# A change to a kernel

A Trainium2 kernel in Tile. Each change is traced through the code before it is run; then its result is given, and at the end why.

## The inputs

From the reference program:

~~~python
kernel_name = 'mk_flamingo_gated_d2_seqx_r8_10b4d6'
~~~

The reference program's inputs, by name, type and shape:

~~~text
x: float32 [4, 256, 256]
ctx_1024: float32 [4, 1601, 128]
mask_BxS2_bf1: bool [4, 1601]
g_xattn: float32 [2]
g_ffn: float32 [2]
L0_xattn_Wq: float32 [256, 256]
L0_xattn_bq: float32 [256]
L0_xattn_Wk: float32 [128, 256]
L0_xattn_bk: float32 [256]
L0_xattn_Wv: float32 [128, 256]
L0_xattn_bv: float32 [256]
L0_xattn_Wkv_dca: float32 [128, 512]
L0_xattn_bkv_dca: float32 [512]
L0_xattn_qn_w: float32 [16]
L0_xattn_qn_b: float32 [16]
L0_xattn_kn_w: float32 [16]
L0_xattn_kn_b: float32 [16]
L0_xattn_kn_dca_w: float32 [16]
L0_xattn_kn_dca_b: float32 [16]
L0_xattn_Wo: float32 [256, 256]
L0_xattn_bo: float32 [256]
L0_ffn_sw1: float32 [128, 256]
L0_ffn_swg: float32 [128, 256]
L0_ffn_sw2: float32 [256, 128]
L0_ffn_rw1: float32 [16, 128, 64]
L0_ffn_rwg: float32 [16, 128, 64]
L0_ffn_rw2: float32 [16, 64, 128]
L0_ffn_Wg: float32 [16, 256]
L0_ffn_Wdown: float32 [64, 256]
L0_ffn_Wup: float32 [256, 64]
L0_ffn_biases: float32 [16]
L1_xattn_Wq: float32 [256, 2048]
L1_xattn_Wk: float32 [128, 1024]
L1_xattn_Wv: float32 [128, 1024]
L1_xattn_Wo: float32 [2048, 256]
L1_ffn_W_up: float32 [1024, 256]
L1_ffn_W_gate: float32 [1024, 256]
L1_ffn_W_down: float32 [256, 1024]
~~~

## The kernel

This version passes the check below. Parts that the changes do not touch are left out, as marked.

~~~python
import math
from contextlib import ExitStack
import concourse.bass as bass
import concourse.tile as tile
from concourse import mybir
from concourse._compat import with_exitstack
from concourse.masks import make_identity
F32 = mybir.dt.float32
BF16 = mybir.dt.bfloat16
I32 = mybir.dt.int32
U8 = mybir.dt.uint8
AF = mybir.ActivationFunctionType
ALU = mybir.AluOpType
AX = mybir.AxisListType
PSUM = bass.MemoryType.PSUM
ORDERED = (
    mybir.EngineType.PE, mybir.EngineType.Activation, mybir.EngineType.DVE, mybir.EngineType.Pool, mybir.EngineType.SP,
)
P = 128
B, S, D = 4, 256, 256
NT = B * S // P
QT = S // P
DC = D // P
S2 = 1601
DCA = 16
NMAIN = S2 - DCA
NKT = (S2 + P - 1) // P
TAIL = S2 % P
TMAIN = TAIL - DCA
H = 16
HD0 = D // H
HG = P // HD0
HD1, NKV = 128, 8
GRP = H // NKV
E, LAT, HID, TOPK = 16, 64, 128, 8
FF = 1024
NFC = FF // P
MASKED = -1.0e30
TAKEN = -3.0e38
def chunks(n, w=512):
    return [(c, min(w, n - c)) for c in range(0, n, w)]
def bc_last(ap, n):
    return ap.unsqueeze(2).to_broadcast([ap.shape[0], ap.shape[1], n])
def bc_mid(ap, n):
    return ap.unsqueeze(1).to_broadcast([ap.shape[0], n, ap.shape[1]])
@with_exitstack
def tile_gated_cross_blocks(ctx: ExitStack, tc: tile.TileContext, a: dict, out: bass.AP):
    nc = tc.nc
    base = ctx.enter_context(tc.tile_pool(name="base", bufs=1))
    small = ctx.enter_context(tc.tile_pool(name="small", bufs=4))
    lnp = ctx.enter_context(tc.tile_pool(name="lnp", bufs=2))
    xs = []
    for t in range(NT):
        xs.append(base.tile([P, D], F32, name=f"x{t}"))
    def load_x(t, queue=nc.sync):
        queue.dma_start(out=xs[t], in_=a["x"][t * P : (t + 1) * P, :])
    xnT = [base.tile([P, DC, S], F32, name=f"xnT{b}") for b in range(B)]
    ident = base.tile([P, P], F32, name="ident")
    make_identity(nc, ident)
    ident_bf = base.tile([P, P], BF16, name="ident_bf")
    nc.vector.tensor_copy(ident_bf, ident)
    ones = base.tile([P, P], F32, name="ones")
    nc.gpsimd.memset(ones, 1.0)
    nhalf = base.tile([P, 4 * H], F32, name="nhalf")
    nc.gpsimd.memset(nhalf, -0.5)
    gate = base.tile([P, 4], F32, name="gate")
    def load_gates():
        for i, n in enumerate(("g_xattn", "g_ffn")):
            nc.sync.dma_start(out=gate[:, 2 * i : 2 * i + 2], in_=a[n].partition_broadcast(P))
    def keep_order(first, engines=ORDERED):
        last = {}
        for ins in list(nc.cur_bb.bb.instructions)[first:]:
            if ins.engine in engines:
                if ins.engine in last:
                    tc.add_manual_dep(
                        ins,
                        last[ins.engine].name,
                        mybir.DependencyInfo(mybir.DependencyClass.NoSync, mybir.DependencyReason.DATA),
                        reason="order",
                    )
                last[ins.engine] = ins
    def layernorm_T(b, pst, tag="ps_t"):
        for _ in layernorm_steps(b, pst, tag):
            pass
    def layernorm_steps(b, pst, tag="ps_t", together=None):
        mv = small.tile([P, QT, 2], F32, name="ln_mv")
        for i in range(QT):
            st = small.tile([P, 6], F32, name="ln_st")
            nc.vector.bn_stats(st, xs[b * QT + i])
            nc.vector.bn_aggr(mv[:, i, :], st)
        rstd = small.tile([P, QT], F32, name="ln_rstd")
# ... lines 92 to 94 left out
        xns = [lnp.tile([P, D], F32, name="xn") for i in range(QT)]
# ... lines 96 to 104 left out
        for i, xn in enumerate(xns):
            pt = pst.tile([P, 512], F32, name=tag)
# ... lines 107 to 113 left out
    def bcast_row(pool, name, n, queue=nc.sync):
        t = pool.tile([P, n], F32, name=f"bc_{name}")
        queue.dma_start(out=t, in_=a[name].partition_broadcast(P))
        return t
    def load(pool, name, shape, src, queue=nc.sync):
        t = pool.tile(shape, F32, name=f"w_{name}")
        queue.dma_start(out=t, in_=src)
        return t
    def load_feed_forward(space):
        at = 0
        def carve(rows, *shape):
            nonlocal at
            n = math.prod(shape)
            t = space[:rows, at : at + n]
            at += n
            names = "xyz"[: len(shape)]
            return t if len(shape) == 1 else t.rearrange(
                f"p ({' '.join(names)}) -> p {' '.join(names)}", **dict(zip(names, shape))
            )
# ... lines 133 to 151 left out
    PARTS = 3
    def select_steps():
        nc.gpsimd.memset(fw["sel"], 0.0)
        yield
        for k in range(PARTS):
            nc.gpsimd.affine_select(
                out=fw["sel"], in_=fw["sel"], pattern=[[-1, E], [0, P]], compare_op=ALU.not_equal, fill=1.0, base=-k * E,
                channel_multiplier=1,
            )
            yield
    def route(b, pst, tag, eng):
        pl = pst.tile([P, 512], F32, name=tag)
# ... lines 164 to 172 left out
        prob = small.tile([P, QT, E], F32, name="prob", bufs=1)
# ... lines 174 to 178 left out
        rank = small.tile([P, QT, E], F32, name="rank", bufs=1)
        nc.vector.tensor_tensor(rank, prob, bc_mid(fw["rbias"], QT), ALU.add)
        top = small.tile([P, QT, TOPK], F32, name="top", bufs=1)
# ... lines 182 to 188 left out
        wsel = small.tile([P, QT, E], F32, name="wsel", bufs=1)
        wsum = small.tile([P, QT], F32, name="wsum", bufs=1)
# ... lines 191 to 195 left out
        parts = small.tile([P, QT, PARTS, E], BF16, name="wparts", bufs=1)
# ... lines 197 to 201 left out
        pt = pst.tile([P, 512], F32, name=tag)
# ... lines 203 to 212 left out
    NS, HS, W = H // 4, 4, 32
    VW = HD0 + 1
    HW = H // 2
    KPAD = NKT * P
    NG = 4
    KH = (NMAIN + 2 * NG - 1) // (2 * NG)
    KG = 2 * KH
    GROUPS = [(g * KG, min(KG, NMAIN - g * KG)) for g in range(NG)]
    kt_stack = ExitStack()
    ktp = kt_stack.enter_context(tc.tile_pool(name="kt", bufs=1))
    kTs_f = [ktp.tile([P, 4 * KPAD], F32, name=f"kT{i}") for i in range(2)]
    with ExitStack() as ph:
        began = len(nc.cur_bb.bb.instructions)
        wp = ph.enter_context(tc.tile_pool(name="l0w", bufs=1))
        fix = ph.enter_context(tc.tile_pool(name="l0x", bufs=1))
        hp = ph.enter_context(tc.tile_pool(name="l0h", bufs=1))
        qp = ph.enter_context(tc.tile_pool(name="l0q", bufs=2))
        lp = ph.enter_context(tc.tile_pool(name="l0last", bufs=1))
        ep = ph.enter_context(tc.tile_pool(name="l0e", bufs=5))
        ps_s = ph.enter_context(tc.tile_pool(name="l0ps_s", bufs=3, space=PSUM))
        ps_g = ph.enter_context(tc.tile_pool(name="l0ps_g", bufs=3, space=PSUM))
        ps_o = ph.enter_context(tc.tile_pool(name="l0ps_o", bufs=1, space=PSUM))
        ps_m = ph.enter_context(tc.tile_pool(name="l0ps_m", bufs=1, space=PSUM))
        kTs = [t[:, : 2 * KPAD].rearrange("p (c k) -> p c k", c=2) for t in kTs_f]
        sq = kTs_f[0][:, 2 * KPAD : 2 * KPAD + 2 * NG * KG].rearrange("p (c k) -> p c k", c=2)
        def bank(pool):
            return pool.tile([P, 512], F32, name="ps_s" if pool is ps_s else "ps_g")
        vps = [fix.tile([P, NKT, H * VW + W - VW], F32, name=f"vp{i}") for i in range(2)]
        ctxs = {}
        def load_context(b, g, queue=nc.sync):
            if b not in ctxs:
                ctxs[b] = fix.tile([P, NMAIN], F32, name="ctx0", bufs=2)
            k0, n = GROUPS[g]
            queue.dma_start(out=ctxs[b][:, k0 : k0 + n], in_=a["ctxT"][:, b, k0 : k0 + n])
        nc.scalar.preload_act_table_set("natural_log_exp_and_others")
        wkv = lp.tile([P, 2 * D], F32, name="w_first")
        brow = wp.tile([1, 2 * D], F32, name="brow")
# ... lines 250 to 262 left out
        NB = B * DCA
        cd = lp.tile([P, NB], F32, name="cd")
        bdca = lp.tile([NB, 2 * D], F32, name="bdca")
        bkv = lp.tile([NB, 2 * D], F32, name="bkv")
        def load_rest():
            wdca = lp.tile([P, 2 * D], F32, name="w_first")
            nc.sync.dma_start(out=wdca, in_=a["Wkv_dca"])
            nc.sync.dma_start(out=cd.rearrange("p (b k) -> p b k", b=B), in_=a["ctxT"][:, :, NMAIN:])
            nc.sync.dma_start(out=bdca, in_=a["bkv_dca"].partition_broadcast(NB))
            for i, n in enumerate(("L0_xattn_bk", "L0_xattn_bv")):
                nc.sync.dma_start(out=bkv[:, i * D : (i + 1) * D], in_=a[n].partition_broadcast(NB))
            for n in ("kn_dca_w", "kn_dca_b"):
                hn[n] = bcast_row(wp, f"L0_xattn_{n}", HD0)
            load_gates()
            for t in range(QT, 2 * QT):
                load_x(t)
            for g in range(NG):
                load_context(1, g)
            wo = load(wp, "wo0", [P, DC, D], a["L0_xattn_Wo"].rearrange("(c p) n -> p c n", p=P))
            bo = bcast_row(wp, "L0_xattn_bo", D)
            for t in range(2 * QT, NT):
                load_x(t)
            return wdca, wo, bo
        bmask = wp.tile([P, HW], F32, name="bmask")
        last_row = wp.tile([P, HW], F32, name="last_row")
        m15 = wp.tile([P, 1], F32, name="m15")
        n15 = wp.tile([P, 1], F32, name="n15")
        hsum = wp.tile([P, 2, 2, W], F32, name="hsum")
        hsel = wp.tile([P, 2, 2, NG, W], F32, name="hsel")
        sel = wp.tile([P, 2, 2, P], F32, name="sel0")
# ... lines 293 to 306 left out
        nc.vector.reduce_sum(m15, last_row, axis=AX.X)
# ... lines 308 to 316 left out
        qps = [fix.tile([P, QT, HS, W], F32, name=f"qp{i}") for i in range(2)]
        for t in qps:
            nc.gpsimd.memset(t, 0.0)
        def zero_padding(t):
            nc.gpsimd.memset(t[:, : NKT - 1, H * VW :], 0.0)
            nc.gpsimd.memset(t[:, NKT - 1], 0.0)
            ones_col = t[:, :, : H * VW].rearrange("p t (h e) -> p t h e", e=VW)[:, :, :, HD0]
            nc.gpsimd.memset(ones_col[:, : NKT - 1], 1.0)
            nc.gpsimd.memset(ones_col[:TMAIN, NKT - 1], 1.0)
        wk = wp.tile([P, 2, P], F32, name="wk")
        wv = wp.tile([P, D], F32, name="wv")
        kbias = wp.tile([P, 2], F32, name="kbias")
        rbias = wp.tile([P, 2], F32, name="rbias")
        w3, b3 = (x.rearrange("p (h e) -> p h e", e=2 * HD0) for x in (wkv, brow))
        def center(dst, src):
            n, g = src.shape[0], src.shape[1]
            sm = small.tile([P, 2 * H], F32, name="cen", bufs=2)[:n, :g]
            nc.vector.reduce_sum(sm, src, axis=AX.X)
            nc.vector.tensor_scalar_mul(sm, sm, 1.0 / HD0)
            nc.vector.tensor_tensor(dst, src, bc_last(sm, HD0), ALU.subtract)
        def log_root(v, y):
            nc.scalar.activation(y, v, AF.Ln)
            nc.scalar.activation(y, y, AF.Exp, scale=-0.5)
        def newton(v, y, t):
            nc.vector.tensor_tensor(t, y, y, ALU.mult)
            nc.vector.scalar_tensor_tensor(t, t, -0.5, v, ALU.mult, ALU.mult)
            nc.vector.scalar_tensor_tensor(v, t, 1.5, y, ALU.add, ALU.mult)
        kdb = [wp.tile([P, DC, HG, DCA], F32, name=f"kdb{b}") for b in range(B)]
        vdb = [wp.tile([P, DC, HG, HD0], F32, name=f"vdb{b}") for b in range(B)]
        def prepare_last():
            rep = lp.tile([NB, B, HG, DCA], F32, name="rep")
# ... lines 348 to 351 left out
            pm = ps_m.tile([P, 512], F32, name="ps_m")
            nc.tensor.matmul(pm[:NB], lhsT=cd, rhs=wdca, start=True, stop=True)
            kv = lp.tile([NB, 2 * D], F32, name="kvd")
            nc.scalar.copy(kv, pm[:NB])
            kd = lp.tile([NB, H, HD0], F32, name="kd")
            vd = lp.tile([NB, H, HD0], F32, name="vd")
# ... lines 358 to 362 left out
            v, y, t = (lp.tile([NB, H], F32, name=f"d_{k}") for k in "vyt")
# ... lines 364 to 367 left out
            sqd = lp.tile([NB, H, HD0], F32, name="sqd")
# ... lines 369 to 379 left out
            pt = ps_m.tile([P, 512], F32, name="ps_m")
# ... lines 381 to 386 left out
            kdT = lp.tile([P, DC, NB], F32, name="kdT")
# ... lines 388 to 394 left out
            for b in range(0, B, 2):
                pv = ps_m.tile([P, 512], F32, name="ps_m")
# ... lines 397 to 404 left out
                vs = lp.tile([P, 2, DC, HG, HD0], F32, name="vs")
# ... lines 406 to 410 left out
        PREPARE_SMALL = (True, False, False, False, False, True, True, True)
        def key_product(b, c, g, ps):
            k0, n = GROUPS[g]
            nc.tensor.matmul(ps[:, :n], lhsT=wk[:, c], rhs=ctxs[b][:, k0 : k0 + n], start=True, stop=True)
        def key_square(c, g, ps):
            k0, n = GROUPS[g]
            nc.scalar.activation(sq[:, c, k0 : k0 + n], ps[:, :n], AF.Square, bias=kbias[:, c : c + 1])
        def key_raw(b, c, g, ps, eng):
            k0, n = GROUPS[g]
            dst = kTs[b % 2][:, c, k0 : k0 + n]
            if eng is nc.scalar:
                nc.scalar.activation(dst, ps[:, :n], AF.Identity, bias=rbias[:, c : c + 1], scale=n15)
            else:
                eng.tensor_scalar(dst, ps[:, :n], n15, rbias[:, c : c + 1], ALU.mult, ALU.add)
        def key_project(b, c, g):
            ps = ps_m.tile([P, 512], F32, name="ps_m")
            key_product(b, c, g, ps)
            key_square(c, g, ps)
            key_raw(b, c, g, ps, nc.scalar)
        roots = {}
        def key_roots(b):
            v, y, t = (hp.tile([P, KH], F32, name=f"r_{k}") for k in "vyt")
            roots[b] = v
            pm = ps_m.tile([P, 512], F32, name="ps_m")
# ... lines 435 to 453 left out
            yield
        def key_scale(b, c, half, pool=None):
            pair = [bank(pool or ps_g) for i in range(2)]
            for h in range(2):
# ... lines 458 to 467 left out
        def value_project(b, t0, pool=None):
            pm = ps_m.tile([P, 512], F32, name="ps_m") if pool is None else bank(pool)
            pm = pm.rearrange("p (k n) -> p k n", k=2)
            m, n = (2, P) if t0 < NKT - 1 else (1, TMAIN)
            for k in range(m):
                k0 = (t0 + k) * P
                nc.tensor.matmul(pm[:n, k], lhsT=ctxs[b][:, k0 : k0 + n], rhs=wv, start=True, stop=True)
            nc.scalar.copy(
                vps[b % 2][:n, t0 : t0 + m, : H * VW].rearrange("p k (h e) -> p k h e", e=VW)[:, :, :, :HD0],
                pm[:n, :m].rearrange("p k (h e) -> p k h e", e=HD0),
            )
        VALUES = range(0, NKT, 2)
        qraw = fix.tile([P, QT, H, HD0], F32, name="qraw")
        q3 = qraw.rearrange("p i h d -> p (i h) d")
        kbs = [fix.tile([P, QT, H, HD0], F32, name=f"kb{i}") for i in range(2)]
        qcs = [fix.tile([P, QT, H], F32, name=f"qc{i}") for i in range(2)]
        heads = fix.tile([P, QT, D], F32, name="heads")
        lasts = fix.tile([P, QT, D], F32, name="lasts")
        def norm_steps(b):
            steps = layernorm_steps(b, None, None, together=turn_tokens)
            return steps
        def turn_tokens(b, xns):
            pt = ps_m.tile([P, 512], F32, name="ps_m")
            for i, xn in enumerate(xns):
                for c in range(DC):
                    k = i * DC + c
                    nc.tensor.transpose(pt[:, k * P : (k + 1) * P], xn[:, c * P : (c + 1) * P], ident)
            nc.scalar.copy(
                xnT[b].rearrange("p c (i t) -> p i c t", i=QT), pt.rearrange("p (i c t) -> p i c t", i=QT, c=DC)
            )
        def query_project(b):
            pm = ps_m.tile([P, QT, D], F32, name="ps_m")
            for i in range(QT):
                for c in range(DC):
                    nc.tensor.matmul(
                        pm[:, i], lhsT=xnT[b][:, c, i * P : (i + 1) * P], rhs=wq[:, c, :], start=c == 0, stop=c == DC - 1
                    )
            nc.vector.tensor_tensor(qraw.rearrange("p i h d -> p i (h d)"), pm, bc_mid(bq, QT), ALU.add)
        def query_steps(b, eng):
            kb = kbs[b % 2].rearrange("p i h d -> p (i h) d")
            sqq = hp.tile([P, QT * H, HD0], F32, name="sqq")
            v, y, t = (small.tile([P, QT * H], F32, name=f"q_{k}", bufs=1) for k in "vyt")
# ... lines 510 to 529 left out
        def last_tokens(b):
            tiles = [(i, c) for i in range(QT) for c in range(DC)]
            pt = ps_m.tile([P, 512], F32, name="ps_m")
# ... lines 533 to 536 left out
            qd = hp.tile([P, 512], F32, name="qd", bufs=2)
            nc.scalar.copy(qd, pt)
            yield
            pm = ps_m.tile([P, 512], F32, name="ps_m")
# ... lines 541 to 549 left out
            mx = small.tile([P, QT * H], F32, name="d_mx", bufs=1)
            nc.vector.tensor_reduce(mx, s3, AX.X, ALU.max)
            pd = hp.tile([P, QT * H, DCA], F32, name="pd")
# ... lines 553 to 556 left out
            sm = small.tile([P, QT * H], F32, name="d_sm", bufs=1)
# ... lines 558 to 561 left out
            pt = ps_m.tile([P, 512], F32, name="ps_m")
# ... lines 563 to 566 left out
            pdT = hp.tile([P, QT * H, DCA], F32, name="pd").rearrange("p h k -> p (h k)")
            nc.scalar.copy(pdT, pt)
            yield
            pm = ps_m.tile([P, 512], F32, name="ps_m")
# ... lines 571 to 580 left out
        LAST_SMALL = (True, True, False, False, True, True)
        slabs = [(b, s) for b in range(B) for s in range(NS)]
        def heads_of(t, s):
            c, par = divmod(s, 2)
            return t[:, :, c * HW + par : (c + 1) * HW : 2]
        def stage_queries(u):
            b, s = slabs[u]
            kb = heads_of(kbs[b % 2], s)
            at = s % 2 * HD0
            dst = qps[s % 2][:, :, :, at : at + HD0]
            nc.gpsimd.memset(dst[:, :, :, HD0 - 1], 0.0)
            nc.gpsimd.tensor_tensor(
                dst[:, :, :, : HD0 - 1], kb[:, :, :, : HD0 - 1],
                kb[:, :, :, HD0 - 1 :].to_broadcast([P, QT, HS, HD0 - 1]), ALU.subtract,
            )
        turned = {}
        def turn_queries(u, k):
            pt = ps_m.tile([P, 512], F32, name="ps_m")
            for i in range(QT):
                nc.tensor.transpose(
                    pt[:, i * P : (i + 1) * P], qps[slabs[u][1] % 2][:, i].rearrange("p h e -> p (h e)"), ident
                )
            t = turned[u, k] = qp.tile([P, S], F32, name="qT0", bufs=5)
            nc.scalar.copy(t, pt[:, :S])
        CW0, NCH = 453, 4
        CLAST = NMAIN - (NCH - 1) * CW0
        greatest_of = {}
        def greatest_tile(u, n, i, r, pool=None):
            b, s = slabs[u]
            if u not in greatest_of:
                greatest_of[u] = small.tile([P, QT, HS, NCH], F32, name="mxs", bufs=2)
# ... lines 612 to 632 left out
        GREATEST = [(n, i) for n in range(NCH - 1) for i in range(QT)] + [(NCH - 1, 0)]
        HALF_SLAB = len(GREATEST)
        def shift(u):
            b, s = slabs[u]
            at = s % 2 * HD0 + HD0 - 1
            mx = small.tile([P, QT, HS], F32, name="mx0", bufs=2)
            nc.vector.tensor_reduce(mx, greatest_of.pop(u), AX.X, ALU.max)
            qc = heads_of(qcs[b % 2], s)
            nc.vector.tensor_tensor(mx, mx, qc, ALU.add)
            nc.vector.tensor_tensor(qps[s % 2][:, :, :, at], qc, mx, ALU.subtract)
        PAIRS = [(j, min(2, NKT - j)) for j in range(0, NKT, 2)]
        TILES = [(j, nj, r) for j, nj in PAIRS for r in (0, 2)]
        SLOTS = len(TILES)
        made = {}
        def attend_tile(u, k):
# ... lines 648 to 661 left out
            def exponentials():
                e = made[u, j, r] = ep.tile([P, 2, 512], F32, name="e")
                for k, ps in enumerate(pair):
                    nc.scalar.activation(e[:, k, : nj * S], ps[:, : nj * S], AF.Exp)
            return exponentials
        summed = {}
        def weigh(u, t):
            b, s = slabs[u]
            if t == 0:
                summed[u] = ps_o.tile([P, 512], F32, name="ps_o")
            j, jj = t // 2 * 2, t % 2
            for r in (0, 2):
                for k in range(2):
                    h = s // 2 * HW + 2 * (r + k) + s % 2
                    nc.tensor.matmul(
                        summed[u][(r + k) * W : (r + k + 1) * W, :S],
                        lhsT=vps[b % 2][:, t, h * VW : h * VW + W],
                        rhs=made[u, j, r][:, k, jj * S : (jj + 1) * S],
                        start=t == 0,
                        stop=t == NKT - 1,
                    )
            if jj == 1 or t == NKT - 1:
                for r in (0, 2):
                    del made[u, j, r]
        oTs = {}
        def take(u):
            oTs[u] = qp.tile([P, S], F32, name="oT", bufs=1)
            nc.scalar.copy(oTs[u], summed.pop(u)[:, :S])
        def put_heads(u):
            b, s = slabs[u]
            oT = oTs.pop(u)
            pt = ps_m.tile([P, 512], F32, name="ps_m")
            for i in range(QT):
                nc.tensor.transpose(pt[:, i * P : (i + 1) * P], oT[:, i * P : (i + 1) * P], ident)
            o4 = pt[:, : QT * P].rearrange("p (i h e) -> p i h e", i=QT, e=W)
            rs = small.tile([P, QT, HS], F32, name="rs0", bufs=2)
            nc.vector.reciprocal(rs, o4[:, :, :, HD0])
            dst = heads_of(heads.rearrange("p i (h d) -> p i h d", d=HD0), s)
            nc.vector.tensor_tensor(
                dst, o4[:, :, :, :HD0], rs.unsqueeze(3).to_broadcast([P, QT, HS, HD0]), ALU.mult
            )
            if s == NS - 1:
                nc.gpsimd.tensor_tensor(heads, heads, lasts, ALU.add)
        aoT = {}
        def turn_heads(b):
            pt = ps_m.tile([P, 512], F32, name="ps_m")
            for k in range(QT * DC):
                i, c = divmod(k, DC)
                nc.tensor.transpose(pt[:, k * P : (k + 1) * P], heads[:, i, c * P : (c + 1) * P], ident)
            aoT[b] = hp.tile([P, QT, DC, P], F32, name="aoT0")
            nc.scalar.copy(aoT[b].rearrange("p i c t -> p (i c t)"), pt)
        def out_project(b):
            pm = ps_m.tile([P, QT, D], F32, name="ps_m")
            for i in range(QT):
                for c in range(DC):
                    nc.tensor.matmul(pm[:, i], lhsT=aoT[b][:, i, c, :], rhs=wo[:, c, :], start=c == 0, stop=c == DC - 1)
            y = hp.tile([P, QT, DC, P], F32, name="aoT0").rearrange("p i c t -> p i (c t)")
            nc.vector.tensor_tensor(y, pm, bc_mid(bo, QT), ALU.add)
            for i in range(QT):
                t = b * QT + i
                nc.gpsimd.tensor_scalar(y[:, i], y[:, i], gate[:, 0:1], None, ALU.mult)
                nc.gpsimd.tensor_tensor(xs[t], xs[t], y[:, i], ALU.add)
        plan, taken = {}, set()
        def place(slot, step):
            plan.setdefault(slot, []).append(step)
        def book(slot, step, parity=1):
            while slot in taken or slot % 2 != parity:
                slot += 1
            taken.add(slot)
            place(slot, step)
            return slot
        def once(it):
            return lambda: next(it, None)
        def chain(at, steps, takes, gap=1, **kw):
            for small_tile in takes:
                if small_tile:
                    at = book(at + gap, once(steps), **kw)
                else:
                    at += gap
                    place(at, once(steps))
            return at
        LEAD = 4
        CATCH_UP = {1: 2, 3: 0, 5: 2, 7: 0}
        BATCH = NS * SLOTS
        for u in range(len(slabs)):
            at = u * SLOTS
            if u + 2 < len(slabs):
                place(at + 4, lambda u=u: stage_queries(u + 2))
                book(at + 8, lambda u=u: turn_queries(u + 2, 0), parity=0)
            if u + 1 < len(slabs):
                book(at + 10, lambda u=u: turn_queries(u + 1, 1), parity=0)
            if u > 0:
                place(at, lambda u=u: take(u - 1))
                done = book(at + 2, lambda u=u: put_heads(u - 1), parity=0)
                if u % NS == 0:
                    at = book(done + 3, lambda u=u: turn_heads(u // NS - 1))
                    book(at + 1, lambda u=u: out_project(u // NS - 1))
        def plan_norm(b, at):
            steps = norm_steps(b)
            place(at, once(steps))
            place(at + 2, once(steps))
            return book(at + 4, once(steps), parity=0)
        def squash_gates():
            nc.scalar.activation(gate, gate, AF.Exp, scale=2.0)
            yield
            nc.vector.tensor_scalar(gate, gate, 1.0, None, ALU.add)
            nc.vector.reciprocal(gate, gate)
            nc.vector.tensor_scalar(gate, gate, -2.0, 1.0, ALU.mult, ALU.add)
            yield
        chain(13, squash_gates(), (False, False))
        for half in range(2):
            place(9 + 2 * half, lambda half=half: key_scale(0, 1, half))
        last = last_tokens(0)
        book(0, once(last))
        prepared = chain(16, prepare_last(), PREPARE_SMALL, gap=2)
        assert chain(prepared, last, LAST_SMALL[1:]) < BATCH
        for b in range(1, B):
            base = (b - 1) * BATCH
            at = plan_norm(b, base)
            at = book(at + 1, lambda b=b: query_project(b))
            asked = chain(at, query_steps(b, nc.gpsimd), (False,) * 9)
            at = base + 1
            for g in range(NG):
                for c in range(2):
                    at = book(at, lambda b=b, c=c, g=g: key_project(b, c, g))
            at = chain(at, key_roots(b), (True, False, False, False))
            for k, (c, half) in enumerate((c, half) for c in range(2) for half in range(2)):
                place(at + 2 + 2 * k, lambda b=b, c=c, half=half: key_scale(b, c, half))
            assert at + 4 < base + 3 * SLOTS - LEAD
            last = last_tokens(b)
            book(asked + 2, once(last))
            for t0 in VALUES:
                at = book(at + 1, lambda b=b, t0=t0: value_project(b, t0))
            assert at < base + BATCH
            assert chain(base + BATCH + SLOTS + 6, last, LAST_SMALL[1:]) < base + 2 * BATCH
            plan_norm(b - 1, b * BATCH + 20)
        for b in range(2, B):
            for g in range(NG):
                place((b - 2) * BATCH + 3 * SLOTS + 8 + g, lambda b=b, g=g: load_context(b, g))
        base = (B - 1) * BATCH
        place(base + 1, lambda: load_feed_forward(kTs_f[0]))
        for n, slot in enumerate((8, 22, 36)):
            chain(base + slot, route(n, ps_m, "ps_m", nc.gpsimd), (True, False, False, False, False, True))
        steps = select_steps()
        for k in range(4):
            place(base + 20 + 8 * k, once(steps))
        ln0, qs0, kr0 = norm_steps(0), query_steps(0, nc.vector), key_roots(0)
        wqh, bqh = wq.rearrange("p c (h e) -> p (c h) e", e=HD0), bq.rearrange("p (h e) -> p h e", e=HD0)
        krow = wp.tile([1, 2, P], F32, name="krow")
        center(wk.rearrange("p c (h e) -> p (c h) e", e=HD0), w3[:, :, :HD0])
        center(krow.rearrange("p c (h e) -> p (c h) e", e=HD0), b3[:, :, :HD0])
        nc.scalar.copy(wv.rearrange("p (h e) -> p h e", e=HD0), w3[:, :, HD0:])
        wdca, wo, bo = load_rest()
        next(ln0)
        pt = ps_m.tile([P, 512], F32, name="ps_m")
# ... lines 817 to 820 left out
        pb = ps_m.tile([P, 512], F32, name="ps_m")
        for c in range(2):
            nc.tensor.matmul(pb[:, c : c + 1], lhsT=krow[:, c], rhs=ones[:1, :1], start=True, stop=True)
        nc.vector.tensor_copy(kbias, pb[:, :2])
        nc.vector.tensor_scalar(rbias, kbias, n15, m15, ALU.mult, ALU.add)
        zero_padding(vps[0])
        def first_keys(g):
            pair = [bank((ps_s, ps_g)[c]) for c in range(2)]
            for c in range(2):
                key_product(0, c, g, pair[c])
            for c in range(2):
                key_square(c, g, pair[c])
                key_raw(0, c, g, pair[c], nc.vector if c == 0 or g % 2 else nc.scalar)
        first_keys(0)
        next(ln0)
        first_keys(1)
        next(ln0)
        center(wqh, wqh)
        center(bqh, bqh)
        first_keys(2)
        query_project(0)
        first_keys(3)
        next(qs0)
        for n in ("qn_w", "qn_b"):
            nc.gpsimd.tensor_scalar(hn[n], hn[n], HD0**-0.5, None, ALU.mult)
        next(kr0)
        next(qs0)
        next(kr0)
        next(qs0)
        values = iter(VALUES)
        value_project(0, next(values))
        value_project(0, next(values), ps_s)
        next(qs0)
        for _ in kr0:
            pass
        for _ in range(3):
            next(qs0)
        key_scale(0, 0, 0, ps_s)
        stage_queries(0)
        stage_queries(1)
        turn_queries(0, 0)
        key_scale(0, 0, 1, ps_g)
        turn_queries(1, 0)
        todo = {(u, r): list(GREATEST) for u in range(len(slabs)) for r in (0, 2)}
        def next_greatest(u, r, pool=None):
            greatest_tile(u, *todo[u, r].pop(0), r, pool)
            if not todo[u, 0] and not todo[u, 2]:
                shift(u)
        for k in range(2 * HALF_SLAB):
            next_greatest(0, k % 2 * 2, (ps_s, ps_g)[k % 2])
            if k == 3:
                for _ in qs0:
                    pass
            if k % 4 == 2 and k < 12:
                value_project(0, next(values))
        for t0 in values:
            value_project(0, t0, ps_s)
        turn_queries(0, 1)
        nc.gpsimd.memset(kTs[1][:, :, NMAIN:], 0.0)
        zero_padding(vps[1])
        ahead = [u for u in range(1, len(slabs)) for k in range(2 * HALF_SLAB)]
        for u, (b, s) in enumerate(slabs):
            for k in range(SLOTS):
# ... lines 884 to 886 left out
                exponentials()
                if u == 0 and k in CATCH_UP:
                    next_greatest(ahead.pop(0), CATCH_UP[k])
                if k % 2 == 0:
                    for t in (k - 2, k - 1):
                        if t >= 0:
                            weigh(u, t)
                    if k == 0 and u > 0:
                        weigh(u - 1, NKT - 1)
                for step in plan.pop(u * SLOTS + k, []):
                    step()
            turned.pop((u, 1))
            turned.pop((u, 0))
        u = len(slabs) - 1
        weigh(u, NKT - 1)
        take(u)
        put_heads(u)
        turn_heads(B - 1)
        out_project(B - 1)
        assert not plan and not ahead
        for _ in layernorm_steps(B - 1, ps_m, "ps_m"):
            pass
        keep_order(began)
    TQ, SETS = 32, 4
    KS = (S2 + SETS - 1) // SETS
    NB1 = (KS + TQ - 1) // TQ
    KP = NB1 * TQ
    CW = (SETS - 1) * KS + KP
    l1_stack = ExitStack()
    l1w = l1_stack.enter_context(tc.tile_pool(name="l1w", bufs=1, side="right"))
    ctxT = [l1w.tile([P, CW], F32, name=f"ctxT{b}") for b in range(B)]
    aq = l1w.tile([P, DC, H, P], F32, name="aq")
    vo = l1w.tile([P, H, D], F32, name="vo")
    masks, gates, contexts = {}, {}, {}
    def prepare_ctx(b, pst, tag):
        cx = contexts[b] = l1w.tile([P, NB1, P], F32, name="cx1", bufs=2)
        for g0 in range(0, NB1, 4):
            n = min(4, NB1 - g0)
            cg = l1w.tile([P, 4, SETS, TQ], F32, name="cg")
# ... lines 926 to 931 left out
            pt = pst.tile([P, 512], F32, name=tag)
# ... lines 933 to 936 left out
    def prepare_mask(b):
        m8 = l1w.tile([P, S2], U8, name="m8")
        nc.sync.dma_start(out=m8, in_=a["mask"][b].partition_broadcast(P))
        ms = l1w.tile([P, KS], U8, name="ms")
# ... lines 941 to 947 left out
        masks[b] = l1w.tile([P, KS], F32, name="mk", bufs=2)
        nc.gpsimd.tensor_scalar(masks[b], ms, 1.0, -MASKED, ALU.subtract, ALU.mult)
        some = small.tile([P, 1], F32, name="some", bufs=2)
        nc.vector.tensor_reduce(some, m8, AX.X, ALU.max)
        gates[b] = small.tile([P, 1], F32, name="gate_b", bufs=2)
        nc.vector.tensor_tensor(gates[b], some, gate[:, 1:2], ALU.mult)
        yield
    with ExitStack() as ph:
# ... lines 956 to 960 left out
        fp = ph.enter_context(tc.tile_pool(name="l1f", bufs=1))
        ft = ph.enter_context(tc.tile_pool(name="l1ft", bufs=2))
        wo1 = fp.tile([P, H, D], F32, name="wo1")
# ... lines 964 to 978 left out
        ep = ph.enter_context(tc.tile_pool(name="ep", bufs=2))
        hold = ph.enter_context(tc.tile_pool(name="hold", bufs=1))
        ps_h = ph.enter_context(tc.tile_pool(name="f0ps_h", bufs=2, space=PSUM))
        ps_w = ph.enter_context(tc.tile_pool(name="f0ps_w", bufs=1, space=PSUM))
        ps_acc = ph.enter_context(tc.tile_pool(name="f0ps_acc", bufs=1, space=PSUM))
        ps_x = ph.enter_context(tc.tile_pool(name="f0ps_x", bufs=2, space=PSUM))
        def fold_steps():
            for kv in range(NKV):
                cols = slice(kv * HD1, (kv + 1) * HD1)
                for r in range(GRP):
                    h = kv * GRP + r
                    pt = ps_x.tile([P, 512], F32, name="ps_x")
                    for c in range(DC):
                        nc.tensor.transpose(pt[:, c * P : (c + 1) * P], wq1[:, c, h * HD1 : (h + 1) * HD1], ident)
                    if r == 0:
                        for i, w in enumerate((wk1, wv1)):
                            nc.tensor.transpose(pt[:, (DC + i) * P : (DC + i + 1) * P], w[:, cols], ident)
                        kvT = ft.tile([P, 2, P], F32, name="kvT")
                        nc.scalar.copy(kvT.rearrange("p i c -> p (i c)"), pt[:, DC * P :])
                    qwT = ft.tile([P, DC, P], F32, name="qwT")
# ... lines 999 to 1002 left out
                    pm = ps_x.tile([P, 512], F32, name="ps_x")
# ... lines 1004 to 1011 left out
        def squared_relu_times(dst, pg, pv, pw=None):
            g = ep.tile([P, 512], F32, name="relu_g")
            nc.scalar.activation(g, pg, AF.Relu)
            g2 = g
            if pw is not None:
                g2 = ep.tile([P, 512], F32, name="wgt_g")
                nc.vector.tensor_tensor(g2, pw, g, ALU.mult)
            t1 = ep.tile([P, 512], F32, name="val_g")
            nc.vector.tensor_tensor(t1, pv, g, ALU.mult)
            nc.gpsimd.tensor_tensor(dst, t1, g2, ALU.mult)
        HALF = 512
        HB = HALF // S
        xlT, shT, accT, sums = {}, {}, {}, {}
        def from_x(half, ps, w, m):
            for k in range(HB):
                for c in range(DC):
                    nc.tensor.matmul(
                        ps[:m, k * S : (k + 1) * S],
                        lhsT=w[:, c, :],
                        rhs=xnT[half * HB + k][:, c, :],
                        start=c == 0,
                        stop=c == DC - 1,
                    )
        def latent(half):
            pl = ps_h.tile([P, 512], F32, name="ps_v")
            from_x(half, pl, wdown.rearrange("p c i l -> p c (i l)"), 2 * LAT)
            xlT[half] = hold.tile([2 * LAT, HALF], F32, name=f"xlT{half}")
            nc.scalar.copy(xlT[half], pl)
        def shared(half):
            pv = ps_h.tile([P, 512], F32, name="ps_v")
            pg = ps_h.tile([P, 512], F32, name="ps_g")
            from_x(half, pv, sw1, HID)
            from_x(half, pg, swg, HID)
            shT[half] = hold.tile([HID, HALF], F32, name=f"shT{half}")
            squared_relu_times(shT[half], pg, pv)
        def expert(half, e):
            pg = ps_h.tile([P, 512], F32, name="ps_g")
            pv = ps_h.tile([P, 512], F32, name="ps_v")
            pw = ps_w.tile([P, 512], F32, name="ps_w")
            nc.tensor.matmul(pv, lhsT=rwv[:LAT, e, :], rhs=xlT[half][:LAT], start=True, stop=True)
            nc.tensor.matmul(pg, lhsT=rwv[LAT:, e, :], rhs=xlT[half][LAT:], start=True, stop=True)
            nc.tensor.matmul(
                pw, lhsT=sel[:, e, :], rhs=wT[:, half * HALF : (half + 1) * HALF], start=True, stop=True
            )
            hT = ep.tile([HID, HALF], F32, name="hT", bufs=6)
            squared_relu_times(hT, pg, pv, pw)
            return hT
        def add_pair(half, e, hTs):
            if e == 0:
                sums[half] = ps_acc.tile([P, 512], F32, name="ps_a")
            for i, hT in enumerate(hTs):
                nc.tensor.matmul(
                    sums[half][i * LAT : (i + 1) * LAT], lhsT=rw2[:, e + i, :], rhs=hT, start=e == 0, stop=e == E - 2
                )
            if e == E - 2:
                accT[half] = hold.tile([2 * LAT, HALF], F32, name="accT")
                nc.scalar.copy(accT[half], sums[half])
        def out_tile(half, i):
            t = half * HALF // P + i
            py = ps_x.tile([P, 512], F32, name="ps_x")
            nc.tensor.matmul(py[:, :D], lhsT=shT[half][:, i * P : (i + 1) * P], rhs=sw2, start=True, stop=False)
            nc.tensor.matmul(py[:, :D], lhsT=accT[half][:, i * P : (i + 1) * P], rhs=wup, start=False, stop=True)
            nc.vector.scalar_tensor_tensor(xs[t], py[:, :D], gate[:, 2:3], xs[t], ALU.mult, ALU.add)
        beside = {}
        def follow(steps, slots):
            for slot in slots:
                beside.setdefault(slot, []).append(lambda: next(steps, None))
# ... lines 1079 to 1089 left out
        shared(0)
        waiting = None
        for k, (half, e) in enumerate((half, e) for half in range(2) for e in range(0, E, 2)):
            hTs = []
            for i in range(2):
                hTs.append(expert(half, e + i))
                for step in beside.pop(2 * k + i, []):
                    step()
            if waiting is not None:
                add_pair(*waiting)
            waiting = (half, e, hTs)
        for step in beside.pop(32):
# ... lines 1102 to 1111 left out
    f1 = ctx.enter_context(tc.tile_pool(name="f1", bufs=1))
    with ExitStack() as ph:
        TT = S // TQ
        ps_sc = ph.enter_context(tc.tile_pool(name="l1ps_sc", bufs=4, space=PSUM))
        ps_m = ph.enter_context(tc.tile_pool(name="l1ps_m", bufs=2, space=PSUM))
        ps_o = ph.enter_context(tc.tile_pool(name="l1ps_o", bufs=1, space=PSUM))
        ps_y = ph.enter_context(tc.tile_pool(name="l1ps_y", bufs=1, space=PSUM))
        began = len(nc.cur_bb.bb.instructions)
        fix = ph.enter_context(tc.tile_pool(name="l1x", bufs=1))
        sp = ph.enter_context(tc.tile_pool(name="l1s", bufs=3))
        ap = ph.enter_context(tc.tile_pool(name="l1a", bufs=1))
        FC = 512
        NC = DC * FF // FC
        names = ("W_upT", "W_gateT", "W_downT")
        signs = [f1.tile([P, DC * FF], BF16, name=f"sign{i}") for i in range(3)]
        scales = f1.tile([P, 3], F32, name="scales")
        xps = [f1.tile([P, PARTS, DC, 2 * S], BF16, name=f"xp{i}") for i in range(2)]
        def quantise():
# ... lines 1130 to 1132 left out
            def fetch(k):
                i, j = todo[k % len(todo)]
                w = got[k] = ap.tile([P, FC], F32, name="w_q", bufs=2)
                n = rows[i].shape[2]
                for c0 in range(0, FC, min(n, FC)):
                    c, at = divmod(j * FC + c0, n)
                    m = min(n, FC)
                    nc.sync.dma_start(out=w[:, c0 : c0 + m], in_=rows[i][:, c, at : at + m])
            asum = small.tile([P, len(todo)], F32, name="asum", bufs=1)
# ... lines 1142 to 1147 left out
            total = small.tile([P, 3], F32, name="asum3", bufs=1)
            nc.vector.reduce_sum(total, asum.rearrange("p (i j) -> p i j", j=NC), axis=AX.X)
            pm = ps_m.tile([P, 512], F32, name="ps_m")
            nc.tensor.matmul(pm[:, :3], lhsT=ones, rhs=total, start=True, stop=True)
            nc.vector.tensor_scalar(scales, pm[:, :3], 1.0 / (D * FF), 1e-8, ALU.mult, ALU.add)
            hi = small.tile([P, 3], F32, name="qhi", bufs=1)
            nc.vector.tensor_scalar_mul(hi, scales, 0.5)
            lo = small.tile([P, 3], F32, name="qlo", bufs=1)
            nc.vector.tensor_scalar_mul(lo, scales, -0.5)
            yield
            for k, (i, j) in enumerate(todo):
# ... lines 1159 to 1161 left out
                below = ap.tile([P, FC], F32, name="q_dn")
# ... lines 1163 to 1167 left out
        def token_parts(b):
            dst = xps[b // 2][:, :, :, b % 2 * S : (b % 2 + 1) * S]
            nc.scalar.copy(dst[:, 0], xnT[b])
            yield
            nc.gpsimd.tensor_tensor(xnT[b], xnT[b], dst[:, 0], ALU.subtract)
            yield
            nc.scalar.copy(dst[:, 1], xnT[b])
            yield
            nc.gpsimd.tensor_tensor(dst[:, 2], xnT[b], dst[:, 1], ALU.subtract)
            yield
        prs = [fix.tile([P, TT, KP], F32, name=f"pr{i}") for i in range(3)]
        pTs = [fix.tile([P, TT, KP], F32, name=f"pT{i}") for i in range(2)]
        for t in prs:
            nc.gpsimd.memset(t[:, :, KS:], 0.0)
        po = ps_o.tile([P, 2, S], F32, name="ps_o")
        queries, found, factor_of, outs, ys = ({} for _ in range(5))
        def project(u):
            b, h = units[u]
            queries[u] = sp.tile([P, S], F32, name="qT1")
            pm = ps_m.tile([P, 512], F32, name="ps_m")
            for c in range(DC):
                nc.tensor.matmul(pm[:, :S], lhsT=aq[:, c, h, :], rhs=xnT[b][:, c, :], start=c == 0, stop=c == DC - 1)
            nc.scalar.copy(queries[u], pm[:, :S])
        def scores(u, t):
            b, h = units[u]
            if t == 0:
                found[u] = sp.tile([P, 2, TT], F32, name="nm1")
            ps = ps_sc.tile([P, 512], F32, name="ps_sc")
# ... lines 1196 to 1207 left out
        def exponentials(u, t):
            p = prs[u % 3][:, t, :KS]
            nc.scalar.activation(
                p, p, AF.Exp, bias=found[u][:, 0, t : t + 1], scale=-1.0, accum_out=found[u][:, 1, t : t + 1]
            )
        QUEUES = (nc.sync, nc.scalar)
        def weigh_sets(u):
            by_query = sp.tile([TQ, SETS, 2, TT], F32, name="bq", bufs=2)
# ... lines 1216 to 1218 left out
            low = sp.tile([TQ, TT], F32, name="low", bufs=2)
            nc.vector.tensor_reduce(low, by_query[:, :, 0].rearrange("p a t -> p t a"), AX.X, ALU.min)
            w = sp.tile([TQ, SETS, TT], F32, name="ws", bufs=2)
# ... lines 1222 to 1224 left out
            part = sp.tile([TQ, SETS, TT], F32, name="part", bufs=2)
# ... lines 1226 to 1229 left out
            factors = sp.tile([P, TT], F32, name="rs1")
# ... lines 1231 to 1234 left out
        def multiply(u):
            factors = factor_of.pop(u)
            for half in range(2):
                ts = slice(half * HALF, (half + 1) * HALF)
                p = prs[u % 3][:, ts, :KS]
                nc.gpsimd.tensor_tensor(p, p, bc_last(factors[:, ts], KS), ALU.mult)
        HALF = TT // 2
        def turn(u, half):
            ts = slice(half * HALF, (half + 1) * HALF)
            nc.vector.transpose(
                pTs[u % 2][:, ts].rearrange("p t k -> p (t k)"), prs[u % 3][:, ts].rearrange("p t k -> p (t k)")
            )
        def attend(u, k):
            b, h = units[u]
            nc.tensor.matmul(
                po[:, u % 2],
                lhsT=contexts[b][:, k, :],
                rhs=pTs[u % 2].rearrange("p t (k q) -> p t k q", q=TQ)[:, :, k, :],
                start=k == 0,
                stop=k == NB1 - 1,
            )
        def take(u):
            outs[u] = sp.tile([P, S], F32, name="ao1", bufs=2)
            nc.scalar.copy(outs[u], po[:, u % 2])
        def project_out(u):
            b, h = units[u]
            if h == 0:
                ys[b] = ps_y.tile([P, QT, D], F32, name="ps_y")
            for i in range(QT):
                nc.tensor.matmul(
                    ys[b][:, i],
                    lhsT=outs[u][:, i * P : (i + 1) * P],
                    rhs=vo[:, h, :],
                    start=(h, i) == (0, 0),
                    stop=(h, i) == (H - 1, QT - 1),
                )
        def add_out(b):
            for i in range(QT):
                t = b * QT + i
                nc.vector.scalar_tensor_tensor(xs[t], ys[b][:, i], gates[b], xs[t], ALU.mult, ALU.add)
        units = [(b, h) for b in range(B) for h in range(H)]
        plan = {}
        def place(beat, *steps):
            plan.setdefault(beat, []).extend(steps)
        def once(it):
            return lambda: next(it, None)
        BETWEEN, AFTER = range(2)
# ... lines 1282 to 1284 left out
            norm = layernorm_steps(b, ps_m, "ps_m")
# ... lines 1286 to 1303 left out
        EARLY = {1: (3, 4), 2: (5, 6)}
# ... lines 1305 to 1345 left out
    with ExitStack() as ph:
        hp = ph.enter_context(tc.tile_pool(name="f1h", bufs=3))
        op = ph.enter_context(tc.tile_pool(name="f1o", bufs=2))
        ps_u = ph.enter_context(tc.tile_pool(name="f1ps_u", bufs=2, space=PSUM))
        ps_g = ph.enter_context(tc.tile_pool(name="f1ps_g", bufs=2, space=PSUM))
        ps_y = ph.enter_context(tc.tile_pool(name="f1ps_y", bufs=2, space=PSUM))
        wu, wgt = (w.rearrange("p (c n) -> p c n", c=DC) for w in signs[:2])
        wd = signs[2].rearrange("p (f n) -> p f n", f=NFC)
        back = small.tile([P, 1], F32, name="back", bufs=1)
# ... lines 1355 to 1357 left out
        def make(half, f):
            pu = ps_u.tile([P, 512], F32, name="ps_u")
            pg = ps_g.tile([P, 512], F32, name="ps_g")
# ... lines 1361 to 1370 left out
            act = op.tile([P, 512], F32, name="silu")
            nc.scalar.activation(act, pu, AF.Silu, scale=scales[:, 0:1])
            h = op.tile([P, 512], F32, name="hidden")
            nc.vector.tensor_tensor(h, pg, act, ALU.mult)
            hs = hidden[half, f] = hp.tile([P, PARTS, 512], BF16, name="hs")
# ... lines 1376 to 1379 left out
        def add(half, f):
            hs = hidden.pop((half, f))
            for i in range(4):
                if f == 0 and i % 2 == 0:
                    pair = ps_y.tile([P, 2, D], F32, name=f"ps_y{i}")
                    sums[i], sums[i + 1] = pair[:, 0], pair[:, 1]
                for n in range(PARTS):
                    nc.tensor.matmul(
                        sums[i],
                        lhsT=hs[:, n, i * P : (i + 1) * P],
                        rhs=wd[:, f, :],
                        start=(f, n, i % 2) == (0, 0, 0),
                        stop=(f, n, i % 2) == (NFC - 1, PARTS - 1, 1),
                    )
            if f == NFC - 1:
                for i in range(4):
                    t = half * 4 + i
                    yo = op.tile([P, D], F32, name="yo")
                    nc.vector.scalar_tensor_tensor(yo, sums[i], back, xs[t], ALU.mult, ALU.add)
                    nc.sync.dma_start(out=out[t * P : (t + 1) * P, :], in_=yo)
# ... lines 1400 to 1407 left out
_AS_IS = [
# ... lines 1409 to 1414 left out
def kernel(**inputs):
# ... lines 1416 to 1435 left out
    for name, v in laid.items():
        v = _np.ascontiguousarray(v)
        arrays[f"in_{name}_dram"] = v
        aps[name] = nc.dram_tensor(f"in_{name}_dram", v.shape, _mybir.dt.from_np(v.dtype), kind="ExternalInput").ap()
    out = nc.dram_tensor("out_0_dram", (B * S, D), _mybir.dt.float32, kind="ExternalOutput").ap()
# ... lines 1441 to 1445 left out
~~~

## The check

Each version is built for the chip and then run in the instruction-level simulator with its race detector on. The run must end, and the outputs must be finite and agree with the reference within bounds. A version can fail by a data race, a semaphore race, a deadlock, NaN or inf, wrong values, a read of memory that it has not written, or a refusal by the build. The simulator fills memory that was never written with NaN and refuses most reads of bytes that still belong to an earlier tile. Tile gives a tile its slot at its first write; tiles of one tag take their slots in the order in which the code first writes them, while other ready work may be reordered; a deadlock over slots is found when the kernel is built.

## Change 1, to the kernel above

~~~diff
--- before.py
+++ after.py
@@ -724,7 +724,7 @@
         plan, taken = {}, set()
         def place(slot, step):
             plan.setdefault(slot, []).append(step)
-        def book(slot, step, parity=1):
+        def book(slot, step, parity=0):
             while slot in taken or slot % 2 != parity:
                 slot += 1
             taken.add(slot)
@@ -747,12 +747,12 @@
             at = u * SLOTS
             if u + 2 < len(slabs):
                 place(at + 4, lambda u=u: stage_queries(u + 2))
-                book(at + 8, lambda u=u: turn_queries(u + 2, 0), parity=0)
+                book(at + 8, lambda u=u: turn_queries(u + 2, 0), parity=1)
             if u + 1 < len(slabs):
-                book(at + 10, lambda u=u: turn_queries(u + 1, 1), parity=0)
+                book(at + 10, lambda u=u: turn_queries(u + 1, 1), parity=1)
             if u > 0:
-                place(at, lambda u=u: take(u - 1))
-                done = book(at + 2, lambda u=u: put_heads(u - 1), parity=0)
+                place(at + 1, lambda u=u: take(u - 1))
+                done = book(at + 3, lambda u=u: put_heads(u - 1), parity=1)
                 if u % NS == 0:
                     at = book(done + 3, lambda u=u: turn_heads(u // NS - 1))
                     book(at + 1, lambda u=u: out_project(u // NS - 1))
@@ -760,7 +760,7 @@
             steps = norm_steps(b)
             place(at, once(steps))
             place(at + 2, once(steps))
-            return book(at + 4, once(steps), parity=0)
+            return book(at + 4, once(steps), parity=1)
         def squash_gates():
             nc.scalar.activation(gate, gate, AF.Exp, scale=2.0)
             yield
@@ -812,28 +812,32 @@
         center(krow.rearrange("p c (h e) -> p (c h) e", e=HD0), b3[:, :, :HD0])
         nc.scalar.copy(wv.rearrange("p (h e) -> p h e", e=HD0), w3[:, :, HD0:])
         wdca, wo, bo = load_rest()
+        def first_products(g):
+            pair = [bank((ps_s, ps_g)[c]) for c in range(2)]
+            for c in range(2):
+                key_product(0, c, g, pair[c])
+            return pair
+        def first_keys(g, pair=None):
+            pair = pair or first_products(g)
+            for c in range(2):
+                key_square(c, g, pair[c])
+                key_raw(0, c, g, pair[c], nc.vector if c == 0 or g % 2 else nc.scalar)
+        first = first_products(0)
+        pb = ps_m.tile([P, 512], F32, name="ps_m")
+        for c in range(2):
+            nc.tensor.matmul(pb[:, c : c + 1], lhsT=krow[:, c], rhs=ones[:1, :1], start=True, stop=True)
+        nc.vector.tensor_copy(kbias, pb[:, :2])
+        nc.vector.tensor_scalar(rbias, kbias, n15, m15, ALU.mult, ALU.add)
+        zero_padding(vps[0])
+        first_keys(0, first)
+        next(ln0)
+        first_keys(1)
         next(ln0)
         pt = ps_m.tile([P, 512], F32, name="ps_m")
         for k in range(4):
             c, h = divmod(k, 2)
             nc.tensor.transpose(pt[:, k * P : (k + 1) * P], hsel[:, c, h].rearrange("p g w -> p (g w)"), ident)
         nc.scalar.copy(sel.rearrange("p c h q -> p (c h q)"), pt)
-        pb = ps_m.tile([P, 512], F32, name="ps_m")
-        for c in range(2):
-            nc.tensor.matmul(pb[:, c : c + 1], lhsT=krow[:, c], rhs=ones[:1, :1], start=True, stop=True)
-        nc.vector.tensor_copy(kbias, pb[:, :2])
-        nc.vector.tensor_scalar(rbias, kbias, n15, m15, ALU.mult, ALU.add)
-        zero_padding(vps[0])
-        def first_keys(g):
-            pair = [bank((ps_s, ps_g)[c]) for c in range(2)]
-            for c in range(2):
-                key_product(0, c, g, pair[c])
-            for c in range(2):
-                key_square(c, g, pair[c])
-                key_raw(0, c, g, pair[c], nc.vector if c == 0 or g % 2 else nc.scalar)
-        first_keys(0)
-        next(ln0)
-        first_keys(1)
         next(ln0)
         center(wqh, wqh)
         center(bqh, bqh)
@@ -887,11 +891,11 @@
                 exponentials()
                 if u == 0 and k in CATCH_UP:
                     next_greatest(ahead.pop(0), CATCH_UP[k])
-                if k % 2 == 0:
-                    for t in (k - 2, k - 1):
+                if k % 2 == 1:
+                    for t in (k - 3, k - 2):
                         if t >= 0:
                             weigh(u, t)
-                    if k == 0 and u > 0:
+                    if k == 1 and u > 0:
                         weigh(u - 1, NKT - 1)
                 for step in plan.pop(u * SLOTS + k, []):
                     step()
~~~

### Trace

1. The diff, hunk by hunk.
 - `book` default parity goes 1 to 0. It decides plan slots for `ps_m` steps (tag `ps_m`, one bank).
 - `turn_queries` books move to parity 1. `take` goes to `at + 1`, `put_heads` to `at + 3` with parity 1 (tags `qT0`, `oT`, `ps_o`).
 - `plan_norm`'s third step goes to parity 1 (`ps_m`, `xnT`).
 - Prologue: `first_products` is split out of `first_keys`. The two group-0 products issue before `pb`, and the `sel` transposes move after `first_keys(1)` (banks of `ps_s`, `ps_g`, `ps_m`; `kbias`, `rbias`, `sel`).
 - Slab loop: `weigh` runs at odd k on `k - 3, k - 2`; the trailing `weigh(u - 1, NKT - 1)` runs at k == 1 (tags `e`, `ps_o`).

2. Constants: NKT = 13, so PAIRS has 7 entries, TILES 14, SLOTS = 14, BATCH = 56. GREATEST has 3*2+1 = 7 entries, so a slab has 14 greatest tiles.

3. Does every t still get weighed, after its `e` is made? k = 1 gives t = -2, -1, both skipped. k = 3 gives 0, 1; k = 7 gives 4, 5; k = 13 gives 10, 11. t = 12 comes at k = 1 of the next slab, or after the loop for the last. At k = 3, t = 0 and 1 need `made[u,0,0]` and `made[u,0,2]`, tiles 0 and 1, made in slots 0 and 1. t = 12 needs tiles 12 and 13 of the old slab, which are made. The `del` happens at t odd or 12, once per pair.

4. Can `ep` with `bufs=5` deadlock? Numbering `e` tiles globally, the pair j, j+1 is weighed in slot j+3. Tile k takes the slot of tile k-5. For odd k, k-5 = j is weighed in slot k-2; for even k, k-5 = j+1 is weighed in slot k-3. Both lie earlier in program order. At most tiles k-3..k are live, four of five. Slab boundaries follow the same count, since 14 is even. No cycle.

5. `ps_o` has one buffer. `weigh(u, 0)` first writes it at k = 3. `take(u-1)` is planned in slot 1; there the loop runs `weigh(u - 1, NKT - 1)` before `for step in plan.pop(...)`. So the stop matmul precedes the copy, and the copy precedes the next start. `put_heads(u-1)` at slot 3 follows `take`; `oT` is released before the next `take`, 14 slots later.

6. Query turns: 9 and 11 per slab, formerly 8 and 10. Is `turned[u+2, 0]` ready for the greatest tiles? `CATCH_UP` puts slab u+2's first greatest tile in slot 10 of slab u; the exact lines 884 to 886 are left out, but the assert `base + 3 * SLOTS - LEAD`, with `LEAD = 4`, names the same point. Slot 9's steps run at the end of slot 9, so the turn precedes it. `shift(u+1)` falls by slot 9, and `turn_queries(u+1, 1)` in slot 11 follows it and precedes slab u+1. `qT0` keeps the allocation order (u+2,0), (u+1,1), with five buffers.

7. Booked slots before the b loop: odd ones 9 (up to slab 13), 11 (up to slab 14) and (from slab 1) 3 of each slab. `turn_heads` gets 59+3 = 62 and `out_project` 64; likewise 118, 120 and 174, 176. `last` takes 0. `prepare_last` takes 18, then 20, 22, 24, 26 placed, then 28, 30, 32. The rest of `last` takes 34, 35, 36, 38, 40, under 56 and after `prepare_last` ends.

8. b = 1: norm 0, 2, 5; `query_project` 6; asked = 15. Keys take 2, 4, 8, 10, 12, 14, 16, 20; roots 22 to 25, so at = 25 and 29 < 38. `key_scale` goes to 27, 29, 31, 33, before slot 38. `last` books 24. Values take 26, 36, 42, 44, 46, 48, 50, under 56. The rest of `last` takes 78, 79, 80, 82, 84. `plan_norm(0, 76)` ends at 83, because 81 is taken, and after `out_project(0)` at 64.

9. b = 2 is the tight one. Norm 56, 58, 61; `query_project` finds 62 and 64 taken and gets 66; asked = 75. Keys: 58, 60, 68, 70, 72, 74, 76, 80. Roots: 82 and 84 are taken, so 86, then 87, 88, 89. Does the assert fail? 89 + 4 = 93 < 56 + 38 = 94 holds, by one. `key_scale` for c = 0 runs at 91 and 93; slab 8's first greatest tile is in slot 94. c = 1 runs at 95 and 97, well before slab 10. Values run from 90 to 102, under 112. `last` books 88.

10. b = 3 is b = 2 plus 56: 149 < 150, values to 158 < 168. Its `last` ends at 196 < 224. Routes: 178 to 184, 192 to 198, 206 to 212. `plan_norm(2, 188)` ends at 195 (193 taken), before `route(2)` at 206. Everything is below 224, so `assert not plan` holds.

11. Overwrites across batches: `key_raw` for b = 2 first writes `kTs[0]` in slot 58, while slab 3's attention ends at 55. `vps[0]` is last read by `weigh(3, 12)`, now in slot 57; b = 2 values start at 90. `lasts` is read by `put_heads(3)` at 59 and rewritten only from 78 on. `stage_queries(8)` at slot 88 follows the `kbs` steps ending at 75. `heads` is read in 62, before `put_heads(4)` at 73. These true and reverse dependencies are tracked by Tile on the accesses, so program order suffices.

12. Prologue: `first_products(0)` reads `wk`, written by `center(wk...)` above it, and `ctxs[0]`, whose load is in lines left out but earlier. It writes two fresh banks, and reads no `kbias`. `kbias` and `rbias` are written before `first_keys(0, first)`; `pair or first_products(g)` takes the nonempty list. Later calls make their own pair.

13. Is `sel` used early? `hsel` comes from lines before; the printed calls moved ahead of `sel` are the `pb` matmuls, the `kbias` and `rbias` writes, `zero_padding`, `key_product`, `key_square`, `key_raw` and the norm, and those do not read it. `kr0` first runs after `first_keys(3)`. `ln0` still gets three `next` calls before `query_project(0)`. The single `ps_m` bank goes pb, pt, then `turn_tokens`, each drained by a copy before the next write.

14. Added ordering by `keep_order`: PE now has the two products before `pb`. They wait only on `wk` and the context load, and nothing they wait on sits behind `pb`. No circular wait. The Trainium skill's PSUM page has engines collide on a shared bank and quadrant; here the product banks and `pb`'s bank are separate tiles of separate pools.

15. Bodies of `attend_tile`, `key_roots`, `key_scale`, `last_tokens`, `prepare_last`, `query_steps` and `route` are partly left out; the verdict does not guess at them. The riskiest new placement is b = 2's `key_scale` in slot 93 before the greatest tile of slot 94, closed by `assert at + 4 < base + 3 * SLOTS - LEAD`, which holds at 93 < 94. No fault was found, so the forecast is a pass.

Verdict before the run: it passes the check (chance of passing: 90 in 100).

### Result

The version passed the check. It also gave the right result on a Trainium2 chip.

## Why change 1 passed

A near version read memory that it had not written, or went out of bounds:

~~~text
RuntimeError: Attempt to read data for sbuf tensor xnT0_72 (id: 14) accessed memory that's uninitialized
~~~

From that version to this one:

~~~diff
--- before.py
+++ after.py
@@ -725,5 +725,5 @@
         def place(slot, step):
             plan.setdefault(slot, []).append(step)
-        def book(slot, step, parity=1):
+        def book(slot, step, parity=0):
             while slot in taken or slot % 2 != parity:
                 slot += 1
@@ -748,10 +748,10 @@
             if u + 2 < len(slabs):
                 place(at + 4, lambda u=u: stage_queries(u + 2))
-                book(at + 8, lambda u=u: turn_queries(u + 2, 0), parity=0)
+                book(at + 8, lambda u=u: turn_queries(u + 2, 0), parity=1)
             if u + 1 < len(slabs):
-                book(at + 10, lambda u=u: turn_queries(u + 1, 1), parity=0)
+                book(at + 10, lambda u=u: turn_queries(u + 1, 1), parity=1)
             if u > 0:
-                place(at, lambda u=u: take(u - 1))
-                done = book(at + 2, lambda u=u: put_heads(u - 1), parity=0)
+                place(at + 1, lambda u=u: take(u - 1))
+                done = book(at + 3, lambda u=u: put_heads(u - 1), parity=1)
                 if u % NS == 0:
                     at = book(done + 3, lambda u=u: turn_heads(u // NS - 1))
@@ -761,5 +761,5 @@
             place(at, once(steps))
             place(at + 2, once(steps))
-            return book(at + 4, once(steps), parity=0)
+            return book(at + 4, once(steps), parity=1)
         def squash_gates():
             nc.scalar.activation(gate, gate, AF.Exp, scale=2.0)
@@ -839,4 +839,5 @@
             nc.tensor.transpose(pt[:, k * P : (k + 1) * P], hsel[:, c, h].rearrange("p g w -> p (g w)"), ident)
         nc.scalar.copy(sel.rearrange("p c h q -> p (c h q)"), pt)
+        next(ln0)
         center(wqh, wqh)
         center(bqh, bqh)
@@ -891,9 +892,9 @@
                 if u == 0 and k in CATCH_UP:
                     next_greatest(ahead.pop(0), CATCH_UP[k])
-                if k % 2 == 0:
-                    for t in (k - 2, k - 1):
+                if k % 2 == 1:
+                    for t in (k - 3, k - 2):
                         if t >= 0:
                             weigh(u, t)
-                    if k == 0 and u > 0:
+                    if k == 1 and u > 0:
                         weigh(u - 1, NKT - 1)
                 for step in plan.pop(u * SLOTS + k, []):
~~~

The easiest place to break is the shuffled prologue. `layernorm_steps` is a generator. `query_project(0)` reads `xnT[b][:, c, i * P : (i + 1) * P]`, and the printed writer of `xnT[0]` before it is `turn_tokens`, reached only by advancing `ln0`. The passing kernel advanced it three times before that read: before the `sel` transposes, after `first_keys(0)` and after `first_keys(1)`.

This version moves those calls but still has three: after `first_keys(0, first)`, after `first_keys(1)`, and after the copy into `sel`.

The near version lacks the last `next(ln0)`, just before `center(wqh, wqh)`. Its message is an uninitialized read of `xnT0_72`. The message names no instruction; the reader is likely `query_project(0)`, the first printed read. The later `plan_norm(0, 76)` step comes too late to help.

The rule that memory must be written before it is read comes from the check's description and the message; the missing write is seen in the code. The near version's remaining differences concern the slab schedule: parities, `take`, `weigh`. They do not supply a write before that first read.

The new schedule holds as well: its tightest bound, `assert at + 4 < base + 3 * SLOTS - LEAD`, passes by one, 93 < 94 and 149 < 150. The result also reports a correct run on the chip.

The trace in hindsight. Step 13 decided it: it counts "three `next` calls before `query_project(0)`", the point at which the near version fails. Recounting the bookings of steps 7 to 10 gives the same slots, with root steps at 86 to 89 for b = 2 and assertion margins of 93 < 94 and 149 < 150. The five `e` buffers of step 4 also recount to at most four live tiles.

Step 6's greatest-tile slots rested on lines left out of the slab loop, and step 11's dating of the `lasts` writes on the unseen parts of `last_tokens`. The pass shows no failure from either, without proving the exact slots. Step 12's order for the group-0 context load also came from left-out lines; the pass settles that the data was there.

To carry over. When a prologue that drives generators by hand is reordered, count the `next` calls that remain before the first reader of what the last step writes, as well as checking slot parity and the schedule assertions.
